# A change to a kernel

A Trainium2 kernel in raw Bass for eight cores. Each change is traced through the code before it is run; then its result is given, and at the end why.

## The reference

~~~python
import numpy as np
import jax
import jax.numpy as jnp
def _softmax(x, axis=-1):
    return jax.nn.softmax(x, axis=axis)
def _gelu(x):
    return jax.nn.gelu(x, approximate=True)
def _silu(x):
    return jax.nn.silu(x)
def _sigmoid(x):
    return jax.nn.sigmoid(x)
def _layernorm(x, axis=-1, eps=1e-5):
    m = jnp.mean(x, axis=axis, keepdims=True)
    v = jnp.var(x, axis=axis, keepdims=True)
    return (x - m) / jnp.sqrt(v + eps)
def _scatter_add(tgt, idx, src, axis=0):
    return tgt.at[idx].add(src)
def _segment_sum(src, seg, n):
    return jax.ops.segment_sum(src, seg, n)
kernel_name = 'mk_seq_preln_d1_jaxref_1024_ed0070'
def setup_inputs(seed: int = 0):
    np.random.seed(seed)
    _w = jnp.asarray
    def _L0_attn_setup():
        import jax, jax.numpy as jnp
        import numpy as np
        NUM_HEADS = 16
        USE_MASKING = True
        NEG_INF = -1000000000.0
        key = jax.random.key(seed)
        k1, k2 = jax.random.split(key)
        B, S, D = (2, 2048, 1024)
        x = jax.random.normal(k1, (B, S, D), dtype=jnp.float32)
        qkv_weights = jax.random.normal(k2, (D, 3 * D), dtype=jnp.float32) * (1.0 / np.sqrt(D))
        return {'x': x, 'qkv_weights': qkv_weights}
    _L0_attn_in = _L0_attn_setup()
    def _L0_ffn_setup():
        import jax, jax.numpy as jnp
        import numpy as np
        B, S, H = (2, 1024, 1024)
        DFF = 2048
        E = 8
        TOPK = 2
        def _expert_ffn(x, w1, b1, w2, b2, wg, bg, w3, b3):
            x1 = jnp.einsum('bsh,hf->bsf', x, w1) + b1
            x2 = jnp.einsum('bsh,hf->bsf', x, w2) + b2
            z = x1 * x2
            s = jax.nn.silu(jnp.einsum('bsf,fg->bsg', z, wg) + bg)
            return jnp.einsum('bsg,gh->bsh', s, w3) + b3
        key = jax.random.key(seed)
        ks = jax.random.split(key, 12)
        sc = 0.02
        return {'x': jax.random.normal(ks[0], (B, S, H), jnp.float32), 'gate_w': jax.random.normal(ks[1], (H, E), jnp.float32) * sc, 'gate_b': jnp.zeros((E,), jnp.float32), 'w1': jax.random.normal(ks[2], (E, H, DFF), jnp.float32) * sc, 'b1': jnp.zeros((E, DFF), jnp.float32), 'w2': jax.random.normal(ks[3], (E, H, DFF), jnp.float32) * sc, 'b2': jnp.zeros((E, DFF), jnp.float32), 'wg': jax.random.normal(ks[4], (E, DFF, DFF), jnp.float32) * sc, 'bg': jnp.zeros((E, DFF), jnp.float32), 'w3': jax.random.normal(ks[5], (E, DFF, H), jnp.float32) * sc, 'b3': jnp.zeros((E, H), jnp.float32)}
    _L0_ffn_in = _L0_ffn_setup()
    _d = {
        "L0_attn_x": _L0_attn_in["x"],
        "L0_attn_qkv_weights": _L0_attn_in["qkv_weights"],
        "L0_ffn_gate_w": _L0_ffn_in["gate_w"],
        "L0_ffn_gate_b": _L0_ffn_in["gate_b"],
        "L0_ffn_w1": _L0_ffn_in["w1"],
        "L0_ffn_b1": _L0_ffn_in["b1"],
        "L0_ffn_w2": _L0_ffn_in["w2"],
        "L0_ffn_b2": _L0_ffn_in["b2"],
        "L0_ffn_wg": _L0_ffn_in["wg"],
        "L0_ffn_bg": _L0_ffn_in["bg"],
        "L0_ffn_w3": _L0_ffn_in["w3"],
        "L0_ffn_b3": _L0_ffn_in["b3"],
    }
    _x0 = _d["L0_attn_x"]
    _d["L0_attn_x"] = jax.random.normal(jax.random.fold_in(jax.random.key(seed), 1), (4, 4096, 1024), dtype=_x0.dtype)
    del _x0
    return _d
def reference(L0_attn_x, L0_attn_qkv_weights, L0_ffn_gate_w, L0_ffn_gate_b, L0_ffn_w1, L0_ffn_b1, L0_ffn_w2, L0_ffn_b2, L0_ffn_wg, L0_ffn_bg, L0_ffn_w3, L0_ffn_b3):
    def _L0_attn_ref(x, qkv_weights):
        import jax, jax.numpy as jnp
        import numpy as np
        NUM_HEADS = 16
        USE_MASKING = True
        NEG_INF = -1000000000.0
        B, S, D = x.shape
        H = NUM_HEADS
        Dh = D // H
        qkv = jnp.einsum('bsd,de->bse', x, qkv_weights)
        qkv = qkv.reshape(-1, 3 * D)
        pre_q = qkv[:, 0 * D:1 * D].reshape(-1, S, H, Dh)
        pre_k = qkv[:, 1 * D:2 * D].reshape(-1, S, H, Dh)
        pre_v = qkv[:, 2 * D:3 * D].reshape(-1, S, H, Dh)
        q = jnp.transpose(pre_q, (0, 2, 1, 3)).reshape(-1, S, Dh)
        v = jnp.transpose(pre_v, (0, 2, 1, 3)).reshape(-1, S, Dh)
        k = jnp.transpose(pre_k, (0, 2, 3, 1)).reshape(-1, S, Dh)
        scale = jnp.asarray(np.sqrt(Dh), dtype=x.dtype)
        a = jnp.einsum('aib,ajb->aij', q, k) / scale
        if USE_MASKING:
            tril = jnp.tril(jnp.ones((S, S), dtype=x.dtype))[None]
            a = tril * a + NEG_INF * (1.0 - tril)
        a = jax.nn.softmax(a, axis=-1)
        heads = jnp.einsum('aij,ajb->aib', a, v)
        heads = heads.reshape(-1, H, S, Dh)
        heads = jnp.transpose(heads, (0, 2, 1, 3)).reshape(-1, S, D)
        return heads
    def _L0_ffn_ref(x, gate_w, gate_b, w1, b1, w2, b2, wg, bg, w3, b3):
        import jax, jax.numpy as jnp
        import numpy as np
        B, S, H = (2, 1024, 1024)
        DFF = 2048
        E = 8
        TOPK = 2
        def _expert_ffn(x, w1, b1, w2, b2, wg, bg, w3, b3):
            x1 = jnp.einsum('bsh,hf->bsf', x, w1) + b1
            x2 = jnp.einsum('bsh,hf->bsf', x, w2) + b2
            z = x1 * x2
            s = jax.nn.silu(jnp.einsum('bsf,fg->bsg', z, wg) + bg)
            return jnp.einsum('bsg,gh->bsh', s, w3) + b3
        logits = jnp.einsum('bsh,he->bse', x, gate_w) + gate_b
        topv, topi = jax.lax.top_k(logits, TOPK)
        probs = jax.nn.softmax(topv, axis=-1)
        out = jnp.zeros_like(x)
        for e in range(E):
            we = jnp.sum(probs * (topi == e), axis=-1)
            y = _expert_ffn(x, w1[e], b1[e], w2[e], b2[e], wg[e], bg[e], w3[e], b3[e])
            out = out + we[..., None] * y
        return out
    x = L0_attn_x
    x = x + _L0_attn_ref(_layernorm(x, axis=-1), L0_attn_qkv_weights)
    x = x + _L0_ffn_ref(_layernorm(x, axis=-1), L0_ffn_gate_w, L0_ffn_gate_b, L0_ffn_w1, L0_ffn_b1, L0_ffn_w2, L0_ffn_b2, L0_ffn_wg, L0_ffn_bg, L0_ffn_w3, L0_ffn_b3)
    return x
~~~

## The kernel

This version passes the check below. Parts that the changes do not touch are left out, as marked.

~~~python
import numpy as np
import ml_dtypes
import collections
from contextlib import ExitStack
import concourse.bass as bass
import concourse.mybir as mybir
from concourse.bass_utils import run_bass_kernel_spmd
F32 = mybir.dt.float32
BF16 = mybir.dt.bfloat16
I32 = mybir.dt.int32
AF = mybir.ActivationFunctionType
ALU = mybir.AluOpType
AX = mybir.AxisListType
B, S, D = 4, 4096, 1024
NH, DH = 16, 64
E, DFF = 8, 2048
NT = 16
NT_SEQ = 32
HC = 8
FC = DFF // 128
GC = DFF // 128
NEG = -1.0e9
NHP = NH // 2
NPB = 6
PLAG = 3
def attention_order():
    ev = []
    def put(time, kind, hp, a, h=0, b=0):
        ev.append((time, len(ev), kind, hp, a, h, b))
# ... lines 30 to 64 left out
    for _, _, kind, hp, a, h, b in ev:
        slot = before = None
# ... lines 67 to 74 left out
ORDER = attention_order()
TAKEN = {"K": "a_k", "Q": "a_q", "V": "v_v", "M": "v_m", "T": "v_t", "S": "a_p", "X": "v_x"}
TB = 256
NTT = TB // 128
CAP = 2048 // TB
NBLK = 4096 // TB + E - 1
NDYN = NBLK - E
NFIRST = 33
NCH = 20
CHUNK = 4096
CST = {}
_o = 0
for _n, _w in (("iota8", 8), ("kT", CAP), ("tri", 64), ("ib", NDYN), ("b1", E), ("icp", NCH), ("pcol", 1), ("slot", NBLK * NTT)):
    CST[_n] = (_o, _o + _w)
    _o += _w
NCST = _o
DX = D + 8
SEMS = (
# ... lines 93 to 100 left out
def build_program():
    nc = bass.Bass("TRN2", target_bir_lowering=False)
    din = {}
    din["x_seq"] = nc.dram_tensor("x_seq", [NT_SEQ, 128, D], F32, kind="ExternalInput").ap()
    din["wq"] = nc.dram_tensor("wq", [NHP * 128, D], F32, kind="ExternalInput").ap()
    din["wk"] = nc.dram_tensor("wk", [NHP // 2 * 128, 2 * D], F32, kind="ExternalInput").ap()
    din["wv"] = nc.dram_tensor("wv", [NHP // 2 * 128, 2 * D], F32, kind="ExternalInput").ap()
    din["gate_w"] = nc.dram_tensor("gate_w", [D, E], F32, kind="ExternalInput").ap()
    din["gate_b"] = nc.dram_tensor("gate_b", [1, E], F32, kind="ExternalInput").ap()
    din["wtab"] = nc.dram_tensor("wtab", [E * NCH * 128, CHUNK], F32, kind="ExternalInput").ap()
    din["btab"] = nc.dram_tensor("btab", [E * 128, 48], F32, kind="ExternalInput").ap()
    din["b3"] = nc.dram_tensor("b3", [E, D], F32, kind="ExternalInput").ap()
    din["cst"] = nc.dram_tensor("cst", [128, NCST], F32, kind="ExternalInput").ap()
    din["cbf"] = nc.dram_tensor("cbf", [128, 7 * 128], BF16, kind="ExternalInput").ap()
    din["ident_f"] = nc.dram_tensor("ident_f", [128, 128], F32, kind="ExternalInput").ap()
    out_hbm = nc.dram_tensor("out", [(NT + 1) * 128, D], F32, kind="ExternalOutput").ap()
    scr = {}
    scr["wq"] = nc.dram_tensor("scr_wq", [NHP * 128, D], BF16, kind="Internal").ap()
    scr["wk"] = nc.dram_tensor("scr_wk", [NHP // 2 * 128, 2 * D], BF16, kind="Internal").ap()
    scr["wv"] = nc.dram_tensor("scr_wv", [NHP // 2 * 128, 2 * D], BF16, kind="Internal").ap()
    scr["att"] = nc.dram_tensor("scr_att", [NT, 128, D], F32, kind="Internal").ap()
    scr["w"] = nc.dram_tensor("scr_w", [(E - 1) * NCH * 128, CHUNK], BF16, kind="Internal").ap()
    scr["b3"] = nc.dram_tensor("scr_b3", [E, D], BF16, kind="Internal").ap()
    scr["xd"] = nc.dram_tensor("scr_xd", [NBLK * TB, DX // 2], F32, kind="Internal").ap()
    with ExitStack() as ctx:
        sb = lambda n, s_, dt: ctx.enter_context(nc.sbuf_tensor(n, s_, dt))
        sm = {n: ctx.enter_context(nc.semaphore(n)) for n in SEMS}
        xst_sem = [ctx.enter_context(nc.semaphore(f"q_xst{j}")) for j in range(8)]
        wq_sem, wk_sem, wv_sem = (ctx.enter_context(nc.semaphore(f"q_w{j}")) for j in "qkv")
        qs_sem = [ctx.enter_context(nc.semaphore(f"q_qs{j}")) for j in range(2)]
        att_sem = [ctx.enter_context(nc.semaphore(f"q_att{j}")) for j in range(4)]
        xo_sem = [ctx.enter_context(nc.semaphore(f"q_xo{j}")) for j in range(NT // 4)]
        w_sem = [ctx.enter_context(nc.semaphore(f"g_w{c}")) for c in range(NCH)]
        ws_sem = [ctx.enter_context(nc.semaphore(f"q_ws{c}")) for c in range(NCH)]
        bs_sem = [ctx.enter_context(nc.semaphore(f"q_bs{j}")) for j in range(2)]
        b_sem = [ctx.enter_context(nc.semaphore(f"g_b{j}")) for j in range(2)]
        b3_sem = [ctx.enter_context(nc.semaphore(f"g_b3{j}")) for j in range(2)]
        y_sem = [ctx.enter_context(nc.semaphore(f"g_y{j}")) for j in range(NTT)]
# ... lines 139 to 153 left out
        asb = lambda n, s_, dt: actx.enter_context(nc.sbuf_tensor(n, s_, dt))
        aps = lambda n, s_, dt: actx.enter_context(nc.psum_tensor(n, s_, dt))
# ... lines 156 to 163 left out
        with ExitStack() as lctx:
            lsb = lambda n, s_, dt: lctx.enter_context(nc.sbuf_tensor(n, s_, dt))
# ... lines 166 to 170 left out
            psTR = [lctx.enter_context(nc.psum_tensor(f"psTR{j}", [128, 1024], BF16)) for j in range(4)]
        kT = [asb(f"kT{j}", [128, S], BF16) for j in range(4)]
# ... lines 173 to 176 left out
        att = [asb(f"att{j}", [128, 512], F32) for j in range(4)]
# ... lines 178 to 184 left out
        with ExitStack() as l2ctx:
            l2sb = lambda n, s_, dt: l2ctx.enter_context(nc.sbuf_tensor(n, s_, dt))
            l2ps = lambda n, s_, dt: l2ctx.enter_context(nc.psum_tensor(n, s_, dt))
# ... lines 188 to 191 left out
            x2 = l2sb("x2", [128, NT * D], F32)
            atl = [l2sb(f"atl{j}", [128, D], F32) for j in range(NT)]
# ... lines 194 to 202 left out
            pos = l2sb("pos", [128, NT * E], F32)
            top = l2sb("top", [128, 4 * NT], F32)
            cmpk = l2sb("cmpk", [128, 64], F32)
            cmpb = l2sb("cmpb", [128, NDYN * E], F32)
            e8 = l2sb("e8", [128, 4 * E], F32)
            eb = l2sb("eb", [128, 2 * NDYN], F32)
            far = l2sb("far", [128, NT * E], F32)
            psT2 = [l2ps(f"psT2{j}", [128, 1024], BF16) for j in range(2)]
            psG = [l2ps(f"psG{j}", [128, 512], F32) for j in range(2)]
            psR = l2ps("psR", [128, 512], F32)
            psN = l2ps("psN", [128, 512], F32)
        fsb = lambda n, s_, dt: ctx.enter_context(nc.sbuf_tensor(n, s_, dt))
# ... lines 215 to 224 left out
        bias = [fsb(f"bias{j}", [128, 48], F32) for j in range(2)]
        b3r = [fsb(f"b3r{j}", [2, D], BF16) for j in range(2)]
        with ExitStack() as wctx:
            wbuf = [wctx.enter_context(nc.sbuf_tensor(f"wbuf{c}", [128, CHUNK], BF16)) for c in range(NCH)]
        psA1 = [ctx.enter_context(nc.psum_tensor(f"psA1{j}", [128, 512], F32)) for j in range(2)]
        psA2 = [ctx.enter_context(nc.psum_tensor(f"psA2{j}", [128, 512], F32)) for j in range(2)]
        psB = [ctx.enter_context(nc.psum_tensor(f"psB{j}", [128, 512], F32)) for j in range(2)]
        psC = [ctx.enter_context(nc.psum_tensor(f"psC{j}", [128, 512], F32)) for j in range(2)]
        def cc(name):
            return cst[:, CST[name][0]:CST[name][1]]
        def te(buf):
            return buf[:, :].rearrange("p (t e) -> p t e", e=E)
        def per_tile(ap):
            return ap.rearrange("p (t o) -> p t o", o=1).broadcast_to([128, NT, E])
        def per_expert(ap, n):
            return ap.rearrange("p (o e) -> p o e", o=1).broadcast_to([128, n, E])
        def sync_program(q):
# ... lines 242 to 248 left out
            def load_q(hp):
                q.dma_start(out=wq_sl[:, :], in_=scr["wq"][hp * 128:(hp + 1) * 128, :]).then_inc(wq_sem, 16)
            def load_k(p2):
                q.dma_start(out=wk_sl[:, :], in_=scr["wk"][p2 * 128:(p2 + 1) * 128, :]).then_inc(wk_sem, 16)
            def load_v(p2):
                q.dma_start(out=wv_sl[:, :], in_=scr["wv"][p2 * 128:(p2 + 1) * 128, :]).then_inc(wv_sem, 16)
            def swap_q(hp):
                q.wait_ge(sm["a_q"], 4 * (hp + 1))
                buf = qT[hp % 2]
                for k in range(2):
                    q.dma_start(out=buf[64 * k:64 * k + 64, 2048:4096],
                                in_=buf[64 - 64 * k:128 - 64 * k, 0:2048]).then_inc(qs_sem[hp % 2], 16)
            def store_att(hp):
                for g in range(4):
                    n = hp * 4 + g
                    q.wait_ge(sm["v_x"], 2 * n + 2)
                    q.dma_start(out=scr["att"][4 * g:4 * g + 4, :, hp * 128:(hp + 1) * 128].rearrange("a p d -> p a d"),
                                in_=att[n % 4][:, :].rearrange("p (a d) -> p a d", a=4)).then_inc(att_sem[n % 4], 16)
# ... lines 267 to 286 left out
            for i in range(NT):
                q.dma_start(out=x2[:, i * D:(i + 1) * D], in_=din["x_seq"][2 * i]).then_inc(xo_sem[i // 4], 16)
                q.dma_start(out=atl[i][:, :], in_=scr["att"][i]).then_inc(xo_sem[i // 4], 16)
            for i in range(NT):
                q.wait_ge(sm["v_add"], i + 1)
                q.dma_start(out=out_hbm[i * 128:(i + 1) * 128, :], in_=x2[:, i * D:(i + 1) * D]).then_inc(sm["q_x2d"], 16)
            q.dma_start(out=out_hbm[NT * 128:, :], in_=x2[:, 0:D]).then_inc(sm["q_x2d"], 16)
            q.wait_ge(sm["g_xd"], 32 * 16)
            q.wait_ge(sm["q_x2d"], 16 * (NT + 1))
            def load_biases(e):
                q.dma_start(out=bias[e % 2][:, :], in_=din["btab"][e * 128:(e + 1) * 128, :]).then_inc(bs_sem[e % 2], 16)
                q.dma_start(out=b3r[e % 2][0:1, :], in_=scr["b3"][e:e + 1, :]).then_inc(bs_sem[e % 2], 16)
            def load_piece(e, c):
                q.wait_ge(sm["g_cast"], 16 * (5 * e + c // 4 + 2))
                r = (e * NCH + c) * 128
                q.dma_start(out=wbuf[c][:, :], in_=scr["w"][r:r + 128, :]).then_inc(ws_sem[c], 16)
            load_biases(0)
            for c in range(NCH):
                load_piece(0, c)
            for b in range(E - 1):
                if b + 1 < E:
                    if b:
                        q.wait_ge(sm["a_s"], GC * b)
                        q.wait_ge(sm["v_z"], FC * b)
                        q.wait_ge(sm["p_c"], 2 * NTT * b)
                    load_biases(b + 1)
                if b + 1 < E - 1:
                    for c in range(16):
                        if c < 8:
                            q.wait_ge(sm["p_a"], FC * b + 4 * (c // 2) + 4)
                        else:
                            q.wait_ge(sm["p_b"], GC * b + 2 * (c - 8) + 2)
                        load_piece(b + 1, c)
                if b + 1 < E - 1:
                    for hh in range(2):
                        for c in (16 + 2 * hh, 17 + 2 * hh):
                            q.wait_ge(sm["p_c"], 2 * NTT * b + NTT * (hh + 1))
                            load_piece(b + 1, c)
        def gpsimd_program(g):
            for buf, nm, sem in ((wk_sl, "wk", sm["g_wk0"]), (wq_sl, "wq", sm["g_wq0"]), (wv_sl, "wv", sm["g_wv0"])):
                g.dma_start(out=buf[:, :], in_=din[nm][0:128, :]).then_inc(sem, 16)
            g.dma_start(out=gb_sb[:, :], in_=din["gate_b"]).then_inc(sm["g_gate"], 16)
            g.dma_start(out=gw_sb[:, :].rearrange("p (c e) -> p c e", c=HC),
# ... lines 330 to 342 left out
            def cast(n):
                g.wait_ge(sm["g_cast"], 16 * (n + 1))
                g.dma_start(out=scr["w"][n * rows:(n + 1) * rows, :],
                            in_=din["wtab"][n * rows:(n + 1) * rows, :]).then_inc(sm["g_cast"], 16)
            def piece_free(b, c):
                if c < 8:
                    g.wait_ge(sm["p_a"], FC * (b - 1) + 4 * (c // 2) + 4)
                elif c < 16:
                    g.wait_ge(sm["p_b"], GC * (b - 1) + 2 * (c - 8) + 2)
                else:
                    g.wait_ge(sm["p_c"], 2 * NTT * (b - 1) + NTT * ((c - 16) // 2 + 1))
# ... lines 354 to 359 left out
            for i in range(NT):
                for dst in (dst1, dst2):
                    g.indirect_dma_start(out=scr["xd"], out_offset=bass.IndirectOffsetOnAxis(ap=dst[:, i:i + 1], axis=0),
                                         in_=xn2[:, i * DX // 2:(i + 1) * DX // 2], in_offset=None).then_inc(sm["g_xd"], 16)
            last_row = g.to_reg((E - 1) * NCH * 128 - 1)
            def add_rows(b):
                for tt in range(NTT):
                    if tt:
                        g.wait_ge(y_sem[tt - 1], 16 * (b + 1))
                    elif b:
                        g.wait_ge(y_sem[NTT - 1], 16 * b)
                    g.wait_ge(sm["v_y"], b * 2 * NTT + NTT + tt + 1)
                    g.indirect_dma_start(out=out_hbm,
                                         out_offset=bass.IndirectOffsetOnAxis(ap=trow[b % 2][:, tt:tt + 1], axis=0),
                                         in_=y_sb[:, tt * D:(tt + 1) * D], in_offset=None,
                                         compute_op=ALU.add).then_inc(y_sem[tt], 16)
            for b in range(E - 2):
                add_rows(b)
                if NFIRST + b < (E - 1) * NCH // 4:
                    cast(NFIRST + b)
            for c in range(NCH):
                piece_free(E - 1, c)
                r = ((E - 1) * NCH + c) * 128
                g.dma_start(out=wbuf[c][:, :], in_=din["wtab"][r:r + 128, :]).then_inc(w_sem[c], 16)
            add_rows(E - 2)
            g.wait_ge(sm["g_cast"], 16 * ((E - 1) * NCH // 4 + 1))
            for b in range(E, NBLK):
                j, d = b % 2, b - E
                g.wait_ge(sm["a_s"], GC * (b - 1))
                g.wait_ge(sm["v_z"], FC * (b - 1))
                g.wait_ge(sm["p_c"], 2 * NTT * (b - 1))
                g.indirect_dma_start(out=bias[j][:, :], out_offset=None, in_=din["btab"],
                                     in_offset=bass.IndirectOffsetOnAxis(ap=idxb[:, d:d + 1], axis=0)
                                     ).then_inc(b_sem[j], 16)
                g.indirect_dma_start(out=b3r[j][:, :], out_offset=None, in_=scr["b3"],
                                     in_offset=bass.IndirectOffsetOnAxis(ap=idx3[0:2, d:d + 1], axis=0)
                                     ).then_inc(b3_sem[j], 16)
                for c in range(NCH):
                    piece_free(b, c)
                    g.indirect_dma_start(out=wbuf[c][:, :], out_offset=None, in_=scr["w"],
                                         in_offset=bass.IndirectOffsetOnAxis(
                                             ap=idxw[:, d * NCH + c:d * NCH + c + 1], axis=0),
                                         bounds_check=last_row, oob_is_err=False
                                         ).then_inc(w_sem[c], 16)
                add_rows(b - 1)
            add_rows(NBLK - 1)
            for j in range(NTT):
                g.wait_ge(y_sem[j], 16 * NBLK)
        def tensor_program(t):
            t.wait_ge(sm["q_const"], 48)
# ... lines 410 to 545 left out
            def rows_back(b, tt):
                if tt == 0:
                    t.wait_ge(sm["q_xr"], 16 * (b + 1))
                if b >= 2:
                    t.wait_ge(sm["v_y"], (b - 1) * 2 * NTT)
                for hc in range(HC):
                    ins = t.transpose(psC[tt % 2][:, :].bitcast(BF16)[:, hc * 128:(hc + 1) * 128],
                                      xrowb[:, tt * DX + hc * 128: tt * DX + (hc + 1) * 128], ident_bf)
                ins.then_inc(sm["p_xt"], 1)
# ... lines 555 to 557 left out
            for b in range(NBLK):
                x = xT[b % 2]
                t.wait_ge(sm["v_xT2"], NTT * (b + 1))
                for f in range(FC):
                    j, m = f % 2, b * FC + f
                    if f % 4 == 0:
                        for c in (f // 2, f // 2 + 1):
                            t.wait_ge(ws_sem[c] if b < E - 1 else w_sem[c], 16 * (b + 1 if b < E - 1 else b + 2 - E))
                    if m >= 2:
                        t.wait_ge(sm["v_z"], m - 1)
                    for ps, wb in ((psA2, wbuf[f // 4 * 2 + 1]), (psA1, wbuf[f // 4 * 2])):
                        for hc in range(HC):
# ... lines 570 to 573 left out
                for gc in range(GC):
                    j, m = gc % 2, b * GC + gc
                    if gc % 2 == 0:
                        c = 8 + gc // 2
                        t.wait_ge(ws_sem[c] if b < E - 1 else w_sem[c], 16 * (b + 1 if b < E - 1 else b + 2 - E))
                    if m >= 2:
                        t.wait_ge(sm["a_s"], m - 1)
                    for f in range(FC):
                        if gc == 0:
# ... lines 583 to 591 left out
                if b < E:
                    t.wait_ge(bs_sem[b % 2], 32 * (b // 2 + 1))
                else:
                    t.wait_ge(b3_sem[b % 2], 16 * ((b - E) // 2 + 1))
                for m in range(2 * NTT):
# ... lines 597 to 602 left out
                    for gc in range(GC):
                        if gc % 8 == 0:
                            c = 16 + hh * 2 + gc // 8
                            t.wait_ge(ws_sem[c] if b < E - 1 else w_sem[c], 16 * (b + 1 if b < E - 1 else b + 2 - E))
                        if m == 0:
                            t.wait_ge(sm["a_s"], b * GC + gc + 1)
                        ins = t.matmul(psC[m % 2][:, :], s_sb[:, gc * TB + tt * 128:gc * TB + (tt + 1) * 128],
                                       wbuf[16 + hh * 2 + gc // 8][:, (gc % 8) * 512:(gc % 8 + 1) * 512],
                                       start=False, stop=(gc == GC - 1))
                    ins.then_inc(sm["p_c"], 1)
        def vector_program(v):
            own = [0]
            def step(ins):
                ins.then_inc(sm["v_self"], 1)
                own[0] += 1
            def settle():
                v.wait_ge(sm["v_self"], own[0])
            v.wait_ge(sm["q_const"], 48)
            v.tensor_scalar(zero_sb[:, D // 2:D // 2 + 1], cc("pcol"), float(NT * 128), None,
                            ALU.add).then_inc(sm["v_tok"], 1)
# ... lines 623 to 635 left out
            def scales(n4):
                v.wait_ge(sm["a_sd"], n4 + 1)
                step(v.reciprocal(sd1[n4 % 2][:, 4:8], sd1[n4 % 2][:, 0:4]))
                settle()
                v.scalar_tensor_tensor(sd1[n4 % 2][:, 8:12],
                                       mv[n4 % 2][:, :].rearrange("p (k o) -> p k o", o=2)[:, :, 0], -1.0,
                                       sd1[n4 % 2][:, 4:8], ALU.mult, ALU.mult).then_inc(sm["v_nb"], 1)
# ... lines 643 to 656 left out
            for kind, hp, a, h, b, slot, before in ORDER:
# ... lines 658 to 698 left out
                elif kind == "X":
# ... lines 700 to 707 left out
                    v.tensor_tensor(att[n4 % 4][:, :].rearrange("p (t h f) -> p t h f", h=2, f=64)[:, :, h, :],
                                    p3[:, :, h * 64:h * 64 + 64],
                                    r4.rearrange("p (t o) -> p t o", o=1).broadcast_to([128, 4, 64]),
                                    ALU.mult).then_inc(sm["v_x"], 1)
            def residual(i4):
                v.wait_ge(xo_sem[i4], 8 * 16)
                for i in range(4 * i4, 4 * i4 + 4):
                    v.scalar_tensor_tensor(x2[:, i * D:(i + 1) * D], x2[:, i * D:(i + 1) * D], 1.0, atl[i][:, :],
                                           ALU.mult, ALU.add, accum_out=sm1[:, i:i + 1]).then_inc(sm["v_add"], 1)
            def col(k, i4):
                return st2[:, k * NT + 4 * i4:k * NT + 4 * i4 + 4]
            settle()
# ... lines 720 to 750 left out
                step(v.scalar_tensor_tensor(te(cnd), te(oh), -8.0, per_expert(cc("iota8"), NT),
                                            ALU.mult, ALU.add))
# ... lines 753 to 761 left out
            step(v.tensor_tensor(tw[:, 0:NT], m1, m2, ALU.subtract))
            v.tensor_tensor(tw[:, NT:2 * NT], m2, m1, ALU.subtract).then_inc(sm["v_top"], 1)
            v.wait_ge(sm["p_rank"], 1)
            cnt, more, cend, base = (e8[:, k * E:(k + 1) * E] for k in range(4))
            rank = psR[:, 0:NT * E].rearrange("p (t e) -> p t e", e=E)
            step(v.tensor_copy(cnt, psN[:, 0:E]))
            step(v.tensor_scalar(te(far), rank, float(TB), None, ALU.is_ge))
            step(v.tensor_tensor(te(pos), rank, per_expert(cc("b1"), NT), ALU.add))
# ... lines 770 to 775 left out
            step(v.tensor_reduce(more, cmpk[:, 0:E * CAP].rearrange("p (e k) -> p e k", k=CAP), AX.X, ALU.add))
            settle()
            step(v.tensor_tensor(cmpk[:, 0:64].rearrange("p (e k) -> p e k", k=E), per_expert(more, E),
# ... lines 779 to 782 left out
            step(v.tensor_tensor(base, cend, more, ALU.subtract))
# ... lines 784 to 787 left out
            step(v.tensor_scalar(base, base, float(TB), float((E - 1) * TB), ALU.mult, ALU.add))
            step(v.tensor_reduce(eb[:, 0:NDYN], te(cmpb), AX.X, ALU.add))
            settle()
            step(v.tensor_tensor(base, base, cc("b1"), ALU.subtract))
            step(v.tensor_scalar(eb[:, 0:NDYN], eb[:, 0:NDYN], -1.0, float(E - 1), ALU.mult, ALU.add))
            settle()
            step(v.tensor_scalar(eb[:, 0:NDYN], eb[:, 0:NDYN], 0.0, None, ALU.max))
            settle()
            step(v.tensor_tensor(te(far), te(far), per_expert(base, NT), ALU.mult))
            settle()
            step(v.tensor_tensor(pos[:, :], pos[:, :], far[:, :], ALU.add))
# ... lines 799 to 801 left out
            step(v.tensor_scalar(idxb[:, :], eb[:, 0:NDYN], 128.0, cc("pcol"), ALU.mult, ALU.add))
# ... lines 803 to 805 left out
            step(v.tensor_scalar(cmpb[:, 0:1], eb[:, 0:1], float(E - 1), None, ALU.is_equal))
# ... lines 807 to 822 left out
            step(v.tensor_copy(ext[:, :, D // 2], cc("icp")[:, 0:NT]))
# ... lines 824 to 828 left out
            def rows_kept(b, tt):
                v.wait_ge(sm["p_xt"], b * NTT + tt + 1)
                v.tensor_copy(xT[b % 2][:, :].rearrange("p (c q2) -> p c q2", c=HC)[:, :, tt * 128:(tt + 1) * 128],
                              psC[tt % 2][:, :].bitcast(BF16).rearrange("p (c q2) -> p c q2", c=HC)
                              ).then_inc(sm["v_xT2"], 1)
# ... lines 834 to 852 left out
            for b in range(NBLK):
                if b < E:
                    v.wait_ge(bs_sem[b % 2], 32 * (b // 2 + 1))
                else:
                    v.wait_ge(b_sem[b % 2], 16 * ((b - E) // 2 + 1))
# ... lines 858 to 876 left out
        def scalar_program(a):
            def roots(n4, buf):
                a.wait_ge(sm["v_var"], n4 + 1)
                a.activation(buf, buf, AF.Sqrt).then_inc(sm["a_sd"], 1)
# ... lines 881 to 930 left out
            def squares(i4):
                for i in range(4 * i4, 4 * i4 + 4):
                    a.wait_ge(sm["v_add"], i + 1)
                    if i:
                        a.wait_ge(sm["a_sq"], i)
                    a.activation(junk2[:, :], x2[:, i * D:(i + 1) * D], AF.Square,
                                 accum_out=sq1[:, i:i + 1]).then_inc(sm["a_sq"], 1)
# ... lines 938 to 949 left out
            def load_rows(b):
                a.dma_start(out=xrow[:, :].rearrange("p (t d) -> p t d", t=NTT),
                            in_=scr["xd"][b * TB:(b + 1) * TB, :].rearrange("(t p) d -> p t d", p=128)
                            ).then_inc(sm["q_xr"], 16)
# ... lines 954 to 957 left out
            for b in range(NBLK):
                bs = bias[b % 2]
                if b < E:
                    a.wait_ge(bs_sem[b % 2], 32 * (b // 2 + 1))
                else:
                    a.wait_ge(b_sem[b % 2], 16 * ((b - E) // 2 + 1))
# ... lines 964 to 988 left out
_CACHE = {}
def _get_program():
    if "nc" not in _CACHE:
        _CACHE["nc"] = build_program()
    return _CACHE["nc"]
def kernel(**inputs):
# ... lines 995 to 1006 left out
    wtab = np.empty((E, NCH, 128, CHUNK), np.float32)
    for n, nm in ((0, "w1"), (1, "w2")):
# ... lines 1009 to 1011 left out
    btab = np.empty((E, 128, 48), np.float32)
    for n, nm in ((0, "b1"), (1, "b2"), (2, "bg")):
        btab[:, :, n * 16:(n + 1) * 16] = arr(nm).reshape(E, 16, 128).transpose(0, 2, 1)
    cst = np.empty((128, NCST), np.float32)
    for nm, val in (("iota8", np.arange(E)), ("kT", TB * (1 + np.arange(CAP))), ("tri", np.triu(np.ones((E, E))).reshape(-1)),
                    ("ib", np.arange(NDYN)), ("b1", TB * np.arange(E)), ("icp", None), ("pcol", np.arange(128)[:, None]),
# ... lines 1018 to 1062 left out
~~~

## The check

Each version is built for the chip and then run in the instruction-level simulator with its race detector on. The run must end, and the outputs must be finite and agree with the reference within bounds. A version can fail by a data race, a semaphore race, a deadlock, NaN or inf, wrong values, a read of memory that it has not written, or a refusal by the build. The simulator fills memory that was never written with NaN and refuses most reads of bytes that still belong to an earlier tile. The race detector takes semaphore waits and drains, with what follows from them, as order. Queue order serves between TensorE's matmuls and transposes, except in the row-tile case below; on another engine it does not order a compute instruction's write after an earlier compute instruction's read, whatever the distance. It also counts as data races, when nothing orders them, two engines on one PSUM bank and 32-partition quadrant, reads included; two matmuls from different row tiles of one tiling mode into one bank and quadrant; and two Pool instructions in which different Q7 cores both read or both write the same 16 partitions, the cores being counted from each operand's start partition. A wait on an engine's compute instruction covers its earlier compute instructions. Most reads of SBUF or PSUM bytes last written under another tensor's name are refused, padding included.

## Change 1, to the kernel above

~~~diff
--- before.py
+++ after.py
@@ -78,13 +78,15 @@
 NTT = TB // 128
 CAP = 2048 // TB
 NBLK = 4096 // TB + E - 1
-NDYN = NBLK - E
-NFIRST = 33
+NDYN = NBLK - 1
+NFIRST = 35
 NCH = 20
 CHUNK = 4096
+NPRE = 8
+NAL = 6
 CST = {}
 _o = 0
-for _n, _w in (("iota8", 8), ("kT", CAP), ("tri", 64), ("ib", NDYN), ("b1", E), ("icp", NCH), ("pcol", 1), ("slot", NBLK * NTT)):
+for _n, _w in (("iota8", 8), ("kT", CAP), ("tri", 64), ("ib", NDYN), ("icp", NCH), ("pcol", 1), ("slot", NBLK * NTT)):
     CST[_n] = (_o, _o + _w)
     _o += _w
 NCST = _o
@@ -119,7 +121,7 @@
     scr["wk"] = nc.dram_tensor("scr_wk", [NHP // 2 * 128, 2 * D], BF16, kind="Internal").ap()
     scr["wv"] = nc.dram_tensor("scr_wv", [NHP // 2 * 128, 2 * D], BF16, kind="Internal").ap()
     scr["att"] = nc.dram_tensor("scr_att", [NT, 128, D], F32, kind="Internal").ap()
-    scr["w"] = nc.dram_tensor("scr_w", [(E - 1) * NCH * 128, CHUNK], BF16, kind="Internal").ap()
+    scr["w"] = nc.dram_tensor("scr_w", [E * NCH * 128, CHUNK], BF16, kind="Internal").ap()
     scr["b3"] = nc.dram_tensor("scr_b3", [E, D], BF16, kind="Internal").ap()
     scr["xd"] = nc.dram_tensor("scr_xd", [NBLK * TB, DX // 2], F32, kind="Internal").ap()
     with ExitStack() as ctx:
@@ -130,9 +132,10 @@
         qs_sem = [ctx.enter_context(nc.semaphore(f"q_qs{j}")) for j in range(2)]
         att_sem = [ctx.enter_context(nc.semaphore(f"q_att{j}")) for j in range(4)]
         xo_sem = [ctx.enter_context(nc.semaphore(f"q_xo{j}")) for j in range(NT // 4)]
+        xl_sem = [ctx.enter_context(nc.semaphore(f"q_xl{j}")) for j in range(NAL)]
         w_sem = [ctx.enter_context(nc.semaphore(f"g_w{c}")) for c in range(NCH)]
         ws_sem = [ctx.enter_context(nc.semaphore(f"q_ws{c}")) for c in range(NCH)]
-        bs_sem = [ctx.enter_context(nc.semaphore(f"q_bs{j}")) for j in range(2)]
+        bs_sem = ctx.enter_context(nc.semaphore("q_bs"))
         b_sem = [ctx.enter_context(nc.semaphore(f"g_b{j}")) for j in range(2)]
         b3_sem = [ctx.enter_context(nc.semaphore(f"g_b3{j}")) for j in range(2)]
         y_sem = [ctx.enter_context(nc.semaphore(f"g_y{j}")) for j in range(NTT)]
@@ -182,6 +185,7 @@
         ring = [aps(f"ring{j}", [128, 1024], F32) for j in range(3)]
         acc = aps("acc", [128, 1024], F32)
         actx.close()
+        wbuf = [ctx.enter_context(nc.sbuf_tensor(f"wbuf{c}", [128, CHUNK], BF16)) for c in range(NPRE)]
         with ExitStack() as l2ctx:
             l2sb = lambda n, s_, dt: l2ctx.enter_context(nc.sbuf_tensor(n, s_, dt))
             l2ps = lambda n, s_, dt: l2ctx.enter_context(nc.psum_tensor(n, s_, dt))
@@ -190,7 +194,7 @@
             xn2b = xn2[:, :].bitcast(BF16)
             xn2T = [l2sb(f"xn2T{j}", [128, HC * 128], BF16) for j in range(2)]
             x2 = l2sb("x2", [128, NT * D], F32)
-            atl = [l2sb(f"atl{j}", [128, D], F32) for j in range(NT)]
+            atl = [l2sb(f"atl{j}", [128, D], F32) for j in range(NAL)]
             sm1 = l2sb("sm1", [128, NT], F32)
             sq1 = l2sb("sq1", [128, NT], F32)
             st2 = l2sb("st2", [128, 5 * NT], F32)
@@ -206,7 +210,6 @@
             cmpb = l2sb("cmpb", [128, NDYN * E], F32)
             e8 = l2sb("e8", [128, 4 * E], F32)
             eb = l2sb("eb", [128, 2 * NDYN], F32)
-            far = l2sb("far", [128, NT * E], F32)
             psT2 = [l2ps(f"psT2{j}", [128, 1024], BF16) for j in range(2)]
             psG = [l2ps(f"psG{j}", [128, 512], F32) for j in range(2)]
             psR = l2ps("psR", [128, 512], F32)
@@ -224,8 +227,7 @@
         y_sb = fsb("y_sb", [128, NTT * D], F32)
         bias = [fsb(f"bias{j}", [128, 48], F32) for j in range(2)]
         b3r = [fsb(f"b3r{j}", [2, D], BF16) for j in range(2)]
-        with ExitStack() as wctx:
-            wbuf = [wctx.enter_context(nc.sbuf_tensor(f"wbuf{c}", [128, CHUNK], BF16)) for c in range(NCH)]
+        wbuf += [fsb(f"wbuf{c}", [128, CHUNK], BF16) for c in range(NPRE, NCH)]
         psA1 = [ctx.enter_context(nc.psum_tensor(f"psA1{j}", [128, 512], F32)) for j in range(2)]
         psA2 = [ctx.enter_context(nc.psum_tensor(f"psA2{j}", [128, 512], F32)) for j in range(2)]
         psB = [ctx.enter_context(nc.psum_tensor(f"psB{j}", [128, 512], F32)) for j in range(2)]
@@ -286,42 +288,24 @@
                 q.wait_ge(att_sem[j], 16 * NHP)
             for i in range(NT):
                 q.dma_start(out=x2[:, i * D:(i + 1) * D], in_=din["x_seq"][2 * i]).then_inc(xo_sem[i // 4], 16)
-                q.dma_start(out=atl[i][:, :], in_=scr["att"][i]).then_inc(xo_sem[i // 4], 16)
+                if i >= NAL:
+                    q.wait_ge(sm["v_add"], i - NAL + 1)
+                q.dma_start(out=atl[i % NAL][:, :], in_=scr["att"][i]).then_inc(xl_sem[i % NAL], 16)
+            def load_piece(c):
+                q.wait_ge(sm["g_cast"], 16 * (c // 4 + 2))
+                q.dma_start(out=wbuf[c][:, :], in_=scr["w"][c * 128:(c + 1) * 128, :]).then_inc(ws_sem[c], 16)
+            for c in range(NPRE):
+                load_piece(c)
             for i in range(NT):
                 q.wait_ge(sm["v_add"], i + 1)
                 q.dma_start(out=out_hbm[i * 128:(i + 1) * 128, :], in_=x2[:, i * D:(i + 1) * D]).then_inc(sm["q_x2d"], 16)
             q.dma_start(out=out_hbm[NT * 128:, :], in_=x2[:, 0:D]).then_inc(sm["q_x2d"], 16)
             q.wait_ge(sm["g_xd"], 32 * 16)
             q.wait_ge(sm["q_x2d"], 16 * (NT + 1))
-            def load_biases(e):
-                q.dma_start(out=bias[e % 2][:, :], in_=din["btab"][e * 128:(e + 1) * 128, :]).then_inc(bs_sem[e % 2], 16)
-                q.dma_start(out=b3r[e % 2][0:1, :], in_=scr["b3"][e:e + 1, :]).then_inc(bs_sem[e % 2], 16)
-            def load_piece(e, c):
-                q.wait_ge(sm["g_cast"], 16 * (5 * e + c // 4 + 2))
-                r = (e * NCH + c) * 128
-                q.dma_start(out=wbuf[c][:, :], in_=scr["w"][r:r + 128, :]).then_inc(ws_sem[c], 16)
-            load_biases(0)
-            for c in range(NCH):
-                load_piece(0, c)
-            for b in range(E - 1):
-                if b + 1 < E:
-                    if b:
-                        q.wait_ge(sm["a_s"], GC * b)
-                        q.wait_ge(sm["v_z"], FC * b)
-                        q.wait_ge(sm["p_c"], 2 * NTT * b)
-                    load_biases(b + 1)
-                if b + 1 < E - 1:
-                    for c in range(16):
-                        if c < 8:
-                            q.wait_ge(sm["p_a"], FC * b + 4 * (c // 2) + 4)
-                        else:
-                            q.wait_ge(sm["p_b"], GC * b + 2 * (c - 8) + 2)
-                        load_piece(b + 1, c)
-                if b + 1 < E - 1:
-                    for hh in range(2):
-                        for c in (16 + 2 * hh, 17 + 2 * hh):
-                            q.wait_ge(sm["p_c"], 2 * NTT * b + NTT * (hh + 1))
-                            load_piece(b + 1, c)
+            q.dma_start(out=bias[0][:, :], in_=din["btab"][0:128, :]).then_inc(bs_sem, 16)
+            q.dma_start(out=b3r[0][0:1, :], in_=scr["b3"][0:1, :]).then_inc(bs_sem, 16)
+            for c in range(NPRE, NCH):
+                load_piece(c)
         def gpsimd_program(g):
             for buf, nm, sem in ((wk_sl, "wk", sm["g_wk0"]), (wq_sl, "wq", sm["g_wq0"]), (wv_sl, "wv", sm["g_wv0"])):
                 g.dma_start(out=buf[:, :], in_=din[nm][0:128, :]).then_inc(sem, 16)
@@ -361,7 +345,7 @@
                 for dst in (dst1, dst2):
                     g.indirect_dma_start(out=scr["xd"], out_offset=bass.IndirectOffsetOnAxis(ap=dst[:, i:i + 1], axis=0),
                                          in_=xn2[:, i * DX // 2:(i + 1) * DX // 2], in_offset=None).then_inc(sm["g_xd"], 16)
-            last_row = g.to_reg((E - 1) * NCH * 128 - 1)
+            last_row = g.to_reg(E * NCH * 128 - 1)
             def add_rows(b):
                 for tt in range(NTT):
                     if tt:
@@ -373,18 +357,10 @@
                                          out_offset=bass.IndirectOffsetOnAxis(ap=trow[b % 2][:, tt:tt + 1], axis=0),
                                          in_=y_sb[:, tt * D:(tt + 1) * D], in_offset=None,
                                          compute_op=ALU.add).then_inc(y_sem[tt], 16)
-            for b in range(E - 2):
-                add_rows(b)
-                if NFIRST + b < (E - 1) * NCH // 4:
-                    cast(NFIRST + b)
-            for c in range(NCH):
-                piece_free(E - 1, c)
-                r = ((E - 1) * NCH + c) * 128
-                g.dma_start(out=wbuf[c][:, :], in_=din["wtab"][r:r + 128, :]).then_inc(w_sem[c], 16)
-            add_rows(E - 2)
-            g.wait_ge(sm["g_cast"], 16 * ((E - 1) * NCH // 4 + 1))
-            for b in range(E, NBLK):
-                j, d = b % 2, b - E
+            g.wait_ge(sm["g_xd"], 32 * 16)
+            g.wait_ge(sm["q_x2d"], 16 * (NT + 1))
+            for b in range(1, NBLK):
+                j, d = b % 2, b - 1
                 g.wait_ge(sm["a_s"], GC * (b - 1))
                 g.wait_ge(sm["v_z"], FC * (b - 1))
                 g.wait_ge(sm["p_c"], 2 * NTT * (b - 1))
@@ -394,6 +370,7 @@
                 g.indirect_dma_start(out=b3r[j][:, :], out_offset=None, in_=scr["b3"],
                                      in_offset=bass.IndirectOffsetOnAxis(ap=idx3[0:2, d:d + 1], axis=0)
                                      ).then_inc(b3_sem[j], 16)
+                g.wait_ge(sm["g_cast"], 16 * (5 * min(b, E - 1) + 6))
                 for c in range(NCH):
                     piece_free(b, c)
                     g.indirect_dma_start(out=wbuf[c][:, :], out_offset=None, in_=scr["w"],
@@ -402,6 +379,8 @@
                                          bounds_check=last_row, oob_is_err=False
                                          ).then_inc(w_sem[c], 16)
                 add_rows(b - 1)
+                if NFIRST + b - 1 < E * NCH // 4:
+                    cast(NFIRST + b - 1)
             add_rows(NBLK - 1)
             for j in range(NTT):
                 g.wait_ge(y_sem[j], 16 * NBLK)
@@ -562,7 +541,7 @@
                     j, m = f % 2, b * FC + f
                     if f % 4 == 0:
                         for c in (f // 2, f // 2 + 1):
-                            t.wait_ge(ws_sem[c] if b < E - 1 else w_sem[c], 16 * (b + 1 if b < E - 1 else b + 2 - E))
+                            t.wait_ge(w_sem[c] if b else ws_sem[c], 16 * max(1, b))
                     if m >= 2:
                         t.wait_ge(sm["v_z"], m - 1)
                     for ps, wb in ((psA2, wbuf[f // 4 * 2 + 1]), (psA1, wbuf[f // 4 * 2])):
@@ -575,7 +554,7 @@
                     j, m = gc % 2, b * GC + gc
                     if gc % 2 == 0:
                         c = 8 + gc // 2
-                        t.wait_ge(ws_sem[c] if b < E - 1 else w_sem[c], 16 * (b + 1 if b < E - 1 else b + 2 - E))
+                        t.wait_ge(w_sem[c] if b else ws_sem[c], 16 * max(1, b))
                     if m >= 2:
                         t.wait_ge(sm["a_s"], m - 1)
                     for f in range(FC):
@@ -589,10 +568,10 @@
                         rows_back(b + 1, (gc - 6) // 3)
                 if b + 1 < NBLK:
                     t.wait_ge(sm["v_xT2"], NTT * (b + 2))
-                if b < E:
-                    t.wait_ge(bs_sem[b % 2], 32 * (b // 2 + 1))
+                if b == 0:
+                    t.wait_ge(bs_sem, 32)
                 else:
-                    t.wait_ge(b3_sem[b % 2], 16 * ((b - E) // 2 + 1))
+                    t.wait_ge(b3_sem[b % 2], 16 * ((b + 1) // 2))
                 for m in range(2 * NTT):
                     hh, tt = m // NTT, m % NTT
                     n = b * 2 * NTT + m
@@ -603,7 +582,7 @@
                     for gc in range(GC):
                         if gc % 8 == 0:
                             c = 16 + hh * 2 + gc // 8
-                            t.wait_ge(ws_sem[c] if b < E - 1 else w_sem[c], 16 * (b + 1 if b < E - 1 else b + 2 - E))
+                            t.wait_ge(w_sem[c] if b else ws_sem[c], 16 * max(1, b))
                         if m == 0:
                             t.wait_ge(sm["a_s"], b * GC + gc + 1)
                         ins = t.matmul(psC[m % 2][:, :], s_sb[:, gc * TB + tt * 128:gc * TB + (tt + 1) * 128],
@@ -710,9 +689,10 @@
                                     r4.rearrange("p (t o) -> p t o", o=1).broadcast_to([128, 4, 64]),
                                     ALU.mult).then_inc(sm["v_x"], 1)
             def residual(i4):
-                v.wait_ge(xo_sem[i4], 8 * 16)
+                v.wait_ge(xo_sem[i4], 4 * 16)
                 for i in range(4 * i4, 4 * i4 + 4):
-                    v.scalar_tensor_tensor(x2[:, i * D:(i + 1) * D], x2[:, i * D:(i + 1) * D], 1.0, atl[i][:, :],
+                    v.wait_ge(xl_sem[i % NAL], 16 * (i // NAL + 1))
+                    v.scalar_tensor_tensor(x2[:, i * D:(i + 1) * D], x2[:, i * D:(i + 1) * D], 1.0, atl[i % NAL][:, :],
                                            ALU.mult, ALU.add, accum_out=sm1[:, i:i + 1]).then_inc(sm["v_add"], 1)
             def col(k, i4):
                 return st2[:, k * NT + 4 * i4:k * NT + 4 * i4 + 4]
@@ -762,40 +742,32 @@
             step(v.tensor_tensor(tw[:, 0:NT], m1, m2, ALU.subtract))
             v.tensor_tensor(tw[:, NT:2 * NT], m2, m1, ALU.subtract).then_inc(sm["v_top"], 1)
             v.wait_ge(sm["p_rank"], 1)
-            cnt, more, cend, base = (e8[:, k * E:(k + 1) * E] for k in range(4))
-            rank = psR[:, 0:NT * E].rearrange("p (t e) -> p t e", e=E)
+            cnt, nblk, cend, base = (e8[:, k * E:(k + 1) * E] for k in range(4))
             step(v.tensor_copy(cnt, psN[:, 0:E]))
-            step(v.tensor_scalar(te(far), rank, float(TB), None, ALU.is_ge))
-            step(v.tensor_tensor(te(pos), rank, per_expert(cc("b1"), NT), ALU.add))
             settle()
             step(v.tensor_tensor(cmpk[:, 0:E * CAP].rearrange("p (e k) -> p e k", k=CAP),
                                  cnt.rearrange("p (e o) -> p e o", o=1).broadcast_to([128, E, CAP]),
                                  cc("kT").rearrange("p (o k) -> p o k", o=1).broadcast_to([128, E, CAP]),
                                  ALU.is_gt))
             settle()
-            step(v.tensor_reduce(more, cmpk[:, 0:E * CAP].rearrange("p (e k) -> p e k", k=CAP), AX.X, ALU.add))
-            settle()
-            step(v.tensor_tensor(cmpk[:, 0:64].rearrange("p (e k) -> p e k", k=E), per_expert(more, E),
+            step(v.tensor_reduce(nblk, cmpk[:, 0:E * CAP].rearrange("p (e k) -> p e k", k=CAP), AX.X, ALU.add))
+            settle()
+            step(v.tensor_tensor(cmpk[:, 0:64].rearrange("p (e k) -> p e k", k=E), per_expert(nblk, E),
                                  cc("tri").rearrange("p (e k) -> p e k", k=E), ALU.mult))
             settle()
             step(v.tensor_reduce(cend, cmpk[:, 0:64].rearrange("p (e k) -> p e k", k=E), AX.X, ALU.add))
             settle()
-            step(v.tensor_tensor(base, cend, more, ALU.subtract))
+            step(v.tensor_tensor(base, cend, nblk, ALU.subtract))
             step(v.tensor_tensor(te(cmpb),
                                  cc("ib").rearrange("p (b o) -> p b o", o=1).broadcast_to([128, NDYN, E]),
                                  per_expert(cend, NDYN), ALU.is_ge))
             settle()
-            step(v.tensor_scalar(base, base, float(TB), float((E - 1) * TB), ALU.mult, ALU.add))
+            step(v.tensor_scalar(base, base, float(TB), None, ALU.mult))
             step(v.tensor_reduce(eb[:, 0:NDYN], te(cmpb), AX.X, ALU.add))
             settle()
-            step(v.tensor_tensor(base, base, cc("b1"), ALU.subtract))
-            step(v.tensor_scalar(eb[:, 0:NDYN], eb[:, 0:NDYN], -1.0, float(E - 1), ALU.mult, ALU.add))
-            settle()
-            step(v.tensor_scalar(eb[:, 0:NDYN], eb[:, 0:NDYN], 0.0, None, ALU.max))
-            settle()
-            step(v.tensor_tensor(te(far), te(far), per_expert(base, NT), ALU.mult))
-            settle()
-            step(v.tensor_tensor(pos[:, :], pos[:, :], far[:, :], ALU.add))
+            step(v.tensor_tensor(te(pos), psR[:, 0:NT * E].rearrange("p (t e) -> p t e", e=E),
+                                 per_expert(base, NT), ALU.add))
+            step(v.tensor_scalar(eb[:, 0:NDYN], eb[:, 0:NDYN], float(E - 1), None, ALU.min))
             settle()
             step(v.tensor_tensor(cnd[:, :], pos[:, :], oh1[:, :], ALU.mult))
             step(v.tensor_tensor(lg2[:, :], pos[:, :], oh2[:, :], ALU.mult))
@@ -803,7 +775,7 @@
             step(v.tensor_copy(idx3[:, :], eb[:, 0:NDYN]))
             step(v.tensor_scalar(eb[:, NDYN:2 * NDYN], eb[:, 0:NDYN], float(NCH * 128), None, ALU.mult))
             step(v.tensor_tensor(cmpb[:, 1:NDYN], eb[:, 1:NDYN], eb[:, 0:NDYN - 1], ALU.is_equal))
-            step(v.tensor_scalar(cmpb[:, 0:1], eb[:, 0:1], float(E - 1), None, ALU.is_equal))
+            step(v.tensor_scalar(cmpb[:, 0:1], eb[:, 0:1], 0.0, None, ALU.is_equal))
             settle()
             step(v.scalar_tensor_tensor(eb[:, NDYN:2 * NDYN], cmpb[:, 0:NDYN], float(2 * E * NCH * 128),
                                         eb[:, NDYN:2 * NDYN], ALU.mult, ALU.add))
@@ -851,10 +823,10 @@
             for tt in range(NTT):
                 rows_kept(0, tt)
             for b in range(NBLK):
-                if b < E:
-                    v.wait_ge(bs_sem[b % 2], 32 * (b // 2 + 1))
+                if b == 0:
+                    v.wait_ge(bs_sem, 32)
                 else:
-                    v.wait_ge(b_sem[b % 2], 16 * ((b - E) // 2 + 1))
+                    v.wait_ge(b_sem[b % 2], 16 * ((b + 1) // 2))
                 for f in range(FC):
                     m = b * FC + f
                     v.wait_ge(sm["p_a"], m + 1)
@@ -957,10 +929,10 @@
             load_rows(0)
             for b in range(NBLK):
                 bs = bias[b % 2]
-                if b < E:
-                    a.wait_ge(bs_sem[b % 2], 32 * (b // 2 + 1))
+                if b == 0:
+                    a.wait_ge(bs_sem, 32)
                 else:
-                    a.wait_ge(b_sem[b % 2], 16 * ((b - E) // 2 + 1))
+                    a.wait_ge(b_sem[b % 2], 16 * ((b + 1) // 2))
                 for f in range(FC):
                     m = b * FC + f
                     a.wait_ge(sm["p_a2"], m + 1)
@@ -1013,8 +985,8 @@
     for n, nm in ((0, "b1"), (1, "b2"), (2, "bg")):
         btab[:, :, n * 16:(n + 1) * 16] = arr(nm).reshape(E, 16, 128).transpose(0, 2, 1)
     cst = np.empty((128, NCST), np.float32)
-    for nm, val in (("iota8", np.arange(E)), ("kT", TB * (1 + np.arange(CAP))), ("tri", np.triu(np.ones((E, E))).reshape(-1)),
-                    ("ib", np.arange(NDYN)), ("b1", TB * np.arange(E)), ("icp", None), ("pcol", np.arange(128)[:, None]),
+    for nm, val in (("iota8", np.arange(E)), ("kT", np.r_[-1.0, TB * np.arange(1, CAP)]), ("tri", np.triu(np.ones((E, E))).reshape(-1)),
+                    ("ib", 1 + np.arange(NDYN)), ("icp", None), ("pcol", np.arange(128)[:, None]),
                     ("slot", 128 * np.arange(NBLK * NTT)[None, :] + np.arange(128)[:, None])):
         if nm == "icp":
             val = 128 * np.arange(NCH)[None, :] + np.arange(128)[:, None]
~~~

### Trace

1. Hunks in order.
 - Constants: NDYN 15 to 22, NFIRST 33 to 35, new NPRE=8 and NAL=6, "b1" dropped from CST.
 - `scr["w"]` holds all 8 experts. `xl_sem` is added; `bs_sem` becomes one semaphore.
 - wbuf[0:8] is allocated before l2ctx, wbuf[8:20] after it. atl becomes a ring of 6; `far` goes.
 - Sync: atl ring waits, early pieces, only block 0 loaded statically.
 - Pool: the static-expert loop goes; gathers run for b=1..22 with a g_cast wait and casts 35..39.
 - TensorE, VectorE and ScalarE: new wait targets on w_sem, ws_sem, b_sem and b3_sem.
 - VectorE routing: more becomes nblk; base, eb and pos are recomputed.
 - Host: kT starts at -1, "ib" starts at 1, "tri" stays `np.triu`.

2. Atl ring. Load i=6 waits `v_add` >= 1, so residual 0 has read atl[0]. Load 15 waits v_add >= 10, so slot 3 (last used by i=9) is free. The reader waits `16 * (i // NAL + 1)`: i=0 gives 16, i=6 gives 32, i=15 gives 48. Each slot has one load in flight. Could sync and VectorE block each other? residual(1) needs x2 loads 4..7; the last is issued after atl 6, which needs v_add 1 from residual(0). residual(3) needs x2 15, behind atl 14, which needs v_add 9, from group 2. No cycle. `xo_sem` now gets four increments per group, matching `4 * 16`.

3. Early pieces. wbuf[0:8] lies where attention buffers were. Sync first waits `att_sem[j], 16 * NHP`, so every attention store has landed; those follow every v_x and the work behind it. `load_piece(c)` waits `16 * (c // 4 + 2)`: c=0 needs 32, c=19 needs 96. Since cast n waits 16*(n+1) and adds 16, count n+2 means cast n has landed. Thus pieces 0..3 need cast 0 and 16..19 need cast 4, which agrees.

4. SBUF. In l2, wbuf 65536 + x2 65536 + atl 24576 + xn2 33024 + xn2T 4096 = 192768 bytes per partition, against about 212992 usable according to the Trainium skill (SBUF). The persistent buffers and several l2 lines are left out, so the total cannot be formed; about 20 KB remains for them. In the expert phase wbuf is still 20 pieces, with growth only in index tiles. wbuf[0:8] enters ctx before l2ctx, so nesting stays last-in first-out.

5. Pool gathers. At b=1: d=0, j=1, and b_sem[1] reaches 16; readers wait `16 * ((b + 1) // 2)` = 16. At b=2, b_sem[0] is waited at 16; at b=22, at 176, the eleventh increment on j=0. Weight waits are `16 * max(1, b)` on w_sem, with b gathers per piece: correct at 1, 11 and 22. `piece_free(1, c)` waits on block 0's matmuls, which waited on ws_sem, so the static write precedes the gather write.

6. Casts. Iteration b waits `16 * (5 * min(b, E - 1) + 6)`: b=1 gives 176 (cast 9), b=5 gives 496 (cast 29), b=6 gives 576 (cast 34), b=7 gives 656 (cast 39). Casts 35..39 are issued at the ends of iterations 1..5, before iteration 7. No wait hangs on a cast issued later. The initial cast loop is left out.

7. Could add_rows hang? Gathers for b come before `add_rows(b - 1)` and need p_c for b-1; the y_sb that block b-1 reuses is released by `add_rows(b - 2)`, issued an iteration earlier. Accumulation into out follows the explicit `g.wait_ge(sm["q_x2d"], 16 * (NT + 1))`.

8. Block counts. kT = [-1, 256, ..., 1792], eight entries. cnt=0 gives 1, cnt=257 gives 2, cnt=2048 gives 8. Every expert has at least one block, and 4096 assignments never need more than 23 blocks, the value of NBLK. The new VectorE steps have settle between dependents, and `ALU.min` takes an SBUF operand with an immediate.

9. Direction of the prefix sum. `per_expert(nblk, E)` puts the expert on the inner axis, so cmpk[e,k] = nblk[k] * tri[e,k]. The host keeps `np.triu(np.ones((E, E))).reshape(-1)`, which is 1 for k >= e. `tensor_reduce(cend, ..., AX.X)` sums over k, so cend[e] = sum of nblk[k] for k >= e. That is a suffix sum: cend[7] = nblk[7], cend[0] = the total.

10. Is that what the old code used? Yes, with a matching reversal: `eb * -1.0 + float(E - 1)` mapped the first dynamic block to expert 7, then `max` with 0, and the first comparison was `is_equal` to E-1 because expert 7 was resident. The old order was descending and consistent with triu.

11. The change removes the reversal: `tensor_scalar(eb, eb, float(E - 1), None, ALU.min)`, and cmpb column 0 is compared with 0.0. It needs ascending cend. A hand run with nblk = 2 for each expert: cend = [16,14,12,10,8,6,4,2], base = cend - nblk = [14,12,10,8,6,4,2,0], times 256. Expert 7's rows go to pos 0..511, blocks 0 and 1; expert 0's go to blocks 14 and 15.

12. The weights for those blocks: block 0 is loaded statically from `scr["w"][c * 128...]` and `btab[0:128]`, expert 0. Block 1: ib=1 is >= no cend, so eb=0, expert 0, and the gather is skipped as out of bounds. Block 2: ib=2 >= cend[7], eb=1, expert 1, while its rows belong to expert 6. Block 14: eb=7, weights of expert 7 on rows of expert 0. The mapping is mirrored. Could a visible line flip it back? dst1 and dst2 come from pos times oh1 and oh2, indexed by true expert, and idxw comes from eb; neither reverses.

13. Size of the error. w1, w2, wg and w3 differ per expert, with scale 0.02. x1 and x2 have deviation near 0.64, and the expert output is a few tenths beside x of order 1. Using another expert replaces that term by an unrelated one: an error of order 0.2 over nearly all rows, all finite.

14. Does the mirror break an ordering first? With nblk >= 1, cend[8-j] >= j, so eb <= b and the cast waits of step 6 still cover the expert gathered. Offsets stay inside the table or are deliberately skipped, and positions stay below 23*256.

15. Weighing: the ring, semaphores, casts and buffer reuse close on the printed lines; space has an undetermined margin. The unchanged `triu` beside ascending expert numbering is certain on every schedule and gives finite wrong outputs. The forecast is a mismatch with the reference.

Verdict before the run: it gives wrong values (chance of passing: 4 in 100).

### Result

The version gave wrong values.

~~~text
output 0 (4, 4096, 1024): relative error 1.653e-01 (under 2e-2 is asked for); farthest at (2, 548, 358): 0.1611778289079666 for -0.839685320854187
~~~

## Trying a fix

Steps 9 to 12 found this: with `np.triu`, `cend` is a suffix sum under an ascending `eb`, so expert weights are mirrored against rows. The finite relative error 1.653e-01 on output 0 is step 13's replaced expert term. The unchanged table needs `np.tril`; the ascending comparisons stay.

~~~diff
--- before.py
+++ after.py
@@ -986,5 +986,5 @@
         btab[:, :, n * 16:(n + 1) * 16] = arr(nm).reshape(E, 16, 128).transpose(0, 2, 1)
     cst = np.empty((128, NCST), np.float32)
-    for nm, val in (("iota8", np.arange(E)), ("kT", np.r_[-1.0, TB * np.arange(1, CAP)]), ("tri", np.triu(np.ones((E, E))).reshape(-1)),
+    for nm, val in (("iota8", np.arange(E)), ("kT", np.r_[-1.0, TB * np.arange(1, CAP)]), ("tri", np.tril(np.ones((E, E))).reshape(-1)),
                     ("ib", 1 + np.arange(NDYN)), ("icp", None), ("pcol", np.arange(128)[:, None]),
                     ("slot", 128 * np.arange(NBLK * NTT)[None, :] + np.arange(128)[:, None])):
~~~

With `np.tril`, two blocks per expert give `cend` 2, 4, ..., 16, and block 2 takes expert 1 for expert 1's rows. As `cend[e]` is at least e + 1, `eb` never exceeds b, so the cast waits still cover every gather. Shapes, counts and space stay the same, and the failing version already ran to its end without a race. What remains is a second value fault in left-out lines, which is unlikely. Chance of passing: 95 in 100.

The patched version passed the check.

The pass confirms that the mirrored mapping was the fault the check met, and no second value fault showed for these inputs; the patched version was not run on a chip. The patch cures the fault: it changes one host constant and adds no wait. It gives up no part of the change, and only one printed line, the product of `nblk` into `cmpk`, reads the "tri" table.

## Why change 1 failed

The rule is that the position of an expert's rows and the index of its weights must name the same expert for each block. `base` places the rows by `cend`, and `eb` turns a block number back into an expert by counting the entries of `cend` that it has reached. With `triu` the rows run from expert 7 down to expert 0 while that count runs up from 0. Before the change `triu` was right, because `-1.0` with `float(E - 1)` reversed the count; `ALU.max` only held it at 0 or above. A chip would be harmed too: the same printed operations give the same mirrored mapping on any schedule (not run there).

The trace in hindsight. Steps 9 to 12 decided it, and their hand numbers recount correctly. One wording in step 11 is off: `eb` column 0 is what is compared with 0.0, and `cmpb` column 0 takes the result. Step 13 is false in "the expert output is a few tenths": 0.02·√1024 = 0.64, z is 0.41, the gate input 0.37, silu rms about 0.19, output about 0.17. Its total of order 0.2 still stands, since two weighted experts replaced by unrelated ones give about 0.18.

The patched version passed with the same buffers and waits, so the build accepts the space that step 4 left open, and no hang of the kind asked in steps 2, 6 and 7 occurs in the check. Step 4 rests partly on left-out l2 and persistent buffers, step 6 on the left-out initial cast loop, and step 7's release of `y_sb` on left-out lines.

To carry over. When a change reverses or un-reverses the order in which experts are laid out in blocks, run the host's triangular mask through the device's prefix sum by hand and check that row positions and weight indices give the same expert for each block.
